# A change to a kernel

A Trainium2 kernel in raw Bass. Each change is traced through the code before it is run; then its result is given, and at the end why.

## The inputs

From the reference program:

~~~python
kernel_name = 'mk_gnn_ffn_d1_gnn_r16_3cc95a'
~~~

The reference program's inputs, by name, type and shape:

~~~text
x: float32 [625, 768]
src: int32 [10000]
dst: int32 [10000]
L0_gnn_W1: float32 [768, 768]
L0_gnn_b1: float32 [768]
L0_gnn_W2: float32 [768, 768]
L0_gnn_b2: float32 [768]
L0_ffn_ln1_g: float32 [768]
L0_ffn_ln1_b: float32 [768]
L0_ffn_ln2_g: float32 [768]
L0_ffn_ln2_b: float32 [768]
L0_ffn_Wq: float32 [12, 768, 64]
L0_ffn_Wk: float32 [12, 768, 64]
L0_ffn_Wv: float32 [12, 768, 64]
L0_ffn_Wp: float32 [768, 768]
L0_ffn_bp: float32 [768]
L0_ffn_Wg: float32 [768, 8]
L0_ffn_W1: float32 [8, 768, 3072]
L0_ffn_b1: float32 [8, 3072]
L0_ffn_W2: float32 [8, 3072, 768]
L0_ffn_b2: float32 [8, 768]
~~~

## The kernel

This version passes the check below. Parts that the changes do not touch are left out, as marked.

~~~python
from contextlib import ExitStack
import concourse.bass as bass
from concourse import mybir
F32 = mybir.dt.float32
F32R = mybir.dt.float32r
BF16 = mybir.dt.bfloat16
F16 = mybir.dt.float16
I32 = mybir.dt.int32
U32 = mybir.dt.uint32
ALU = mybir.AluOpType
ACT = mybir.ActivationFunctionType
AX = mybir.AxisListType.X
N, D = 625, 768
NE = 10000
H, HS = 12, 64
E, DF = 8, 3072
EPS = 1e-5
P = 125
C = N // P
HALF = 314
NP = 2 * HALF
DC = D // 128
HB = D // 2
PAIRS = H // 2
# ... lines 25 to 31 left out
K_OVER = N // CAP
TILES = E + K_OVER
CH = 3 * D
# ... lines 35 to 41 left out
GNN1, GNN2, WV, WQ, WK, WP = range(6)
# ... lines 43 to 45 left out
F_SLOT = (0, 1, 2, 0, 1, 2, 0, 3, 1, 2, 0, 1)
E_SLOT = 2
TURN_X = {16: (0, 1), 19: (2, 3), 22: (4, 5), 25: (6, 7)}
LOW_X = {20: 0, 21: 1, 23: 2, 24: 3, 26: 4, 27: 5, 29: 6, 30: 7, 35: 8, 36: 9}
MEANS_AT = 14
LOW_W = {39: 0, 42: 1, 45: 2, 48: 3, 51: 4, 54: 5, 57: 6, 60: 7}
# ... lines 52 to 57 stand in the diff
def pairs(hi_lo_a, hi_lo_b):
    (ah, al), (bh, bl) = hi_lo_a, hi_lo_b
    return ((ah, bh), (ah, bl), (al, bh))
def build(nc, x, src, dst, gW1, gb1, gW2, gb2, ln1_g, ln1_b, ln2_g, ln2_b,
          Wq, Wk, Wv, Wp, bp, Wg, W1, b1, W2, b2, out):
    ctx = ExitStack()
    with ctx:
        def sb(name, shape, dt, stack=ctx):
            return stack.enter_context(nc.sbuf_tensor(name, shape, dt))
        def sem(name):
            return ctx.enter_context(nc.semaphore(name))
# ... lines 69 to 76 left out
        x1_d = nc.dram_tensor("x1_d", (N, D), F32, kind="Internal").ap()
        xf_d = nc.dram_tensor("xf_d", (N, D), F32, kind="Internal").ap()
        hs_d = nc.dram_tensor("hs_d", ((TILES + 1) * CAP, D), F32, kind="Internal").ap()
        ys_d = nc.dram_tensor("ys_d", ((TILES + 1) * CAP, D), F32, kind="Internal").ap()
        ident = sb("ident", [128, 128], F32)
        cmask = sb("cmask", [P, (C - 1) * P + 126], F32)
        before = sb("before", [P, P], BF16)
# ... lines 84 to 92 left out
        bc = [sb(f"bc{i}", [128, D], F32) for i in range(2)]
# ... lines 94 to 101 left out
        rx = sb("rx", [P, 2, C], F32)
        mv = sb("mv", [P, 2], F32)
        rstd = sb("rstd", [P, 1], F32)
        var = sb("var", [P, C], F32)
        root = sb("root", [P, C], F32)
# ... lines 107 to 116 stand in the diff
        slot1 = sb("slot1", [P, C], I32)
        over = sb("over", [1, 1 + K_OVER], I32)
        raw = [sb(f"raw{i}", [128, CH], F32) for i in range(F_RAWS)]
        whi = [sb(f"whi{i}", [128, CH], F32R) for i in range(F_SLOTS - 1)]
        wlo = [sb(f"wlo{i}", [128, CH], F32R) for i in range(F_SLOTS - 1)]
        RW = region("rw", 2 * CH,
                    [("h0", [P, C, D], F32)],
                    [("whi2", [128, CH], F32R), ("wlo2", [128, CH], F32R)],
                    [("xfb", [P, C, D], F32)])
        h0, xfb = RW["h0"], RW["xfb"]
        whi.append(RW["whi2"])
        wlo.append(RW["wlo2"])
        RB = 7680
        R0 = region("r0", RB,
                    [("S", [P, C, NP], I32), ("ohs", [P, EU, 626], BF16), ("ohd", [P, EU, HALF], BF16)],
                    [("h1h", [P, C, D], F32R), ("h1l", [P, C, D], F32R)],
                    [("xf", [P, C, D], F32), ("n1", [P, C, D], F32)],
                    [("qh", [128, PAIRS, NP], F32R), ("ql", [128, PAIRS, NP], F32R)],
                    [("whi3", [128, CH], F32R), ("wlo3", [128, CH], F32R),
                     ("hs", [128, D], F32), ("hgf", [128, DC, CAP], F32),
                     ("hgh", [128, DC, CAP], F32R), ("hgl", [128, DC, CAP], F32R)])
        R1 = region("r1", RB + 608,
                    [("xTh", [128, DC, NP], F32R), ("xTl", [128, DC, NP], F32R)],
# ... lines 140 to 146 stand in the diff
        R2 = region("r2", RB,
                    [("cint0", [P, C, HALF], I32), ("cint1", [P, C, HALF], I32), ("cint2", [P, C, HALF], I32),
                     ("ei", [P, 2, EC], I32), ("ef", [P, 4, EC], F32), ("iota16", [P, 626], F16)],
                    [("Sh", [P, C, NP], F32R), ("Sl", [P, C, NP], F32R), ("aff1", [128, DC, P], F32)],
                    [("whif", [128, CH], F32R), ("wlof", [128, CH], F32R)],
                    [("kh", [128, PAIRS, NP], F32R), ("kl", [128, PAIRS, NP], F32R)],
                    [("x2", [P, C, D], F32), ("base", [P, C, D], F32)])
        R3 = region("r3", RB,
                    [("xs", [P, C, D], F32), ("tmp", [P, 2, D], F32),
                     ("b1r", [96, 2, 128], F32)],
                    [("vh", [P, C, D], F32R), ("vl", [P, C, D], F32R)],
                    [("n2", [P, C, D], F32), ("h2T", [128, DC, NP], F32)],
# ... lines 159 to 164 left out
        S, ohs, ohd = R0["S"], R0["ohs"], R0["ohd"]
# ... lines 166 to 170 left out
        pr, pT = R1["pr"], (R1["pTh"], R1["pTl"])
# ... lines 172 to 179 left out
        k_ = (R2["kh"], R2["kl"])
# ... lines 181 to 187 left out
        ps = ctx.enter_context(nc.psum_tensor("ps", [128, 8, 512], F32))
        def two(b, rows_=128):
            return ps[0:rows_, b:b + 2, 0:HALF]
        def wide(b, rows_):
            return ps[0:rows_, b:b + 2, 0:HB]
        def halves(t):
            return t.rearrange("p (a b) -> p a b", a=2)
# ... lines 195 to 215 stand in the diff
        s_zero, s_xfst, s_xfld, s_x1ld = (sem(n) for n in ("hs_zeroed", "xf_stored", "xf_back", "x1_back"))
        s_x1st = [sem(f"x1_stored{c}") for c in range(C)]
        s_iota, s_const, s_pool = sem("columns_numbered"), sem("consts_made"), sem("pool_steps")
        s_raw = [sem(f"raw_in{i}") for i in range(RAWS)]
        s_fhi, s_flo = sem("front_hi"), sem("front_lo")
        s_var, s_root = sem("variances_made"), sem("roots_made")
        s_vec, s_act = sem("vector_steps"), sem("scalar_steps")
        s_oh, s_ohused = sem("onehots_made"), sem("onehots_used")
        s_cint = sem("counts_read")
        s_ones, s_big, s_bigs, s_bigi = (sem(n) for n in ("ones_made", "big_marked", "big_summed", "big_known"))
        s_S, s_deg, s_dinv, s_Shi, s_Slo = (sem(n) for n in ("adj_made", "deg_done", "dinv_made", "adj_hi", "adj_lo"))
        s_lsum, s_nmean, s_lsq = sem("rows_summed"), sem("means_made"), sem("squares_summed")
        s_xc, s_xtr, s_xTh, s_xTl, s_xb = sem("x_centred"), sem("x_turned"), sem("xT_hi"), sem("xT_lo"), sem("x_plus_b2")
        s_p1, s_hev, s_h0h, s_h0l = sem("x_transformed"), sem("h0_read"), sem("h0_hi"), sem("h0_lo")
        s_ag0 = sem("first_aggregated")
        s_misc, s_miscev = sem("vectors_turned"), sem("vectors_read")
        s_agg, s_aggh, s_aggl = sem("aggregated"), sem("agg_hi", ), sem("agg_lo")
        s_tb, s_xw, s_t, s_hh, s_hl = sem("hidden_biased"), sem("transformed"), sem("hidden_scaled"), sem("hidden_hi"), sem("hidden_lo")
# ... lines 234 to 243 stand in the diff
        s_scat, s_b2g, s_base2 = sem("tokens_sent"), sem("b2_in"), sem("base_with_b2")
        s_hs0, s_hs, s_hgT, s_hga, s_hgh, s_hgl = (sem(n) for n in (
            "first_tile_in", "tile_in", "tile_turned", "tile_scaled", "tile_hi", "tile_lo"))
        s_used, s_mhi, s_mlo = (sem(n) for n in ("chunks_used", "expert_hi", "expert_lo"))
        s_hidev, s_hidT, s_bia, s_hTh2, s_hTl2 = (sem(n) for n in (
            "hid_read", "hid_turned", "hid_biased", "hidT_hi", "hidT_lo"))
        s_yg = [sem(f"y_back{c}") for c in range(C)]
        s_yev, s_yst, s_ylast, s_zt, s_fin, s_out = (sem(n) for n in (
# ... lines 252 to 271 left out
        USED = {GNN1: (s_p1, C), GNN2: (s_xw, C), WV: (s_pj, C), WQ: (s_pj, C + PAIRS),
                WK: (s_pj, C + 2 * PAIRS), WP: (s_wp, C)}
# ... lines 274 to 280 left out
        def xT_part(t, i):
            c, hf = divmod(i, 2)
# ... lines 283 to 293 left out
        def _(sp):
            sp.dma_start(ei[:, 0, :], edge(src)).then_inc(s_edges, 16)
            sp.dma_start(ei[:, 1, :], edge(dst)).then_inc(s_edges, 16)
            sp.dma_start(xs[:, :, :], tok(x)).then_inc(s_x, 16)
            sp.wait_ge(s_x, 16)
            mats = (gW1, gW2, Wv, Wq, Wk, Wp)
            for n in range(FRONT):
                m, half = divmod(n, 2)
                r = raw[n % F_RAWS]
                if n >= F_RAWS:
                    sp.wait_ge(*split(n - F_RAWS + 1))
                if m in (WQ, WK, WV):
                    for c in range(3):
                        sp.dma_start(wview(r)[:, c, :].rearrange("p (h s) -> p h s", h=H),
                                     head(mats[m])[3 * half + c]).then_inc(s_raw[n % F_RAWS], 16)
                else:
                    sp.dma_start(wview(r), mat(mats[m])[:, 3 * half:3 * half + 3, :]
                                 ).then_inc(s_raw[n % F_RAWS], 16)
            def weights(e, t):
                for n in range(SCH):
                    if not isinstance(t, int) or n >= RAWS:
                        sp.wait_ge(s_mlo, SCH * t + n + 1 - RAWS)
# ... lines 316 to 322 stand in the diff
                                     W1v[e, :, :, n * FW:(n + 1) * FW]).then_inc(s_raw[n % RAWS], 16)
                    else:
                        sp.dma_start(wview(r), W2v[e, :, JW * (n - FCH):JW * (n - FCH + 1), :]
                                     ).then_inc(s_raw[n % RAWS], 16)
            weights(0, 0)
            with sp.Fori(1, E) as t:
                weights(t, t)
            sp.wait_ge(s_route, 1)
            n_over = sp.value_load(over[0:1, 0:1], min_val=0, max_val=K_OVER)
            with sp.Fori(0, K_OVER) as s:
                e = sp.value_load(over[0:1, bass.ds(s + 1, 1)], min_val=0, max_val=E - 1)
                with sp.If(s < n_over):
                    weights(e, s + E)
            for c in range(C):
                sp.wait_ge(s_fin, c + 1)
                sp.dma_start(tok(out)[:, c, :], x2[:, c, :]).then_inc(s_out, 16)
            sp.wait_ge(s_out, 16 * C)
        @block.gpsimd
        def _(g):
# ... lines 342 to 345 left out
            step(gp.memset(ident[:, :], 0.0))
            gp.affine_select(out=ident[:, :], in_=ident[:, :], compare_op=ALU.not_equal, fill=1.0,
                             base=0, pattern=[[-1, 128]], channel_multiplier=1).then_inc(s_const, 1)
            gp.memset(onesb[:, :], 1.0).then_inc(s_const, 1)
            step(gp.memset(cmask[:, :], 0.0))
            gp.affine_select(out=cmask[:, (C - 1) * P:], in_=cmask[:, (C - 1) * P:], compare_op=ALU.is_ge, fill=-1e30,
# ... lines 352 to 357 left out
            step(gp.memset(tri8[:, :, :], float(CAP)))
# ... lines 359 to 365 left out
            for i, a in enumerate((gb1, gb2)):
                g.dma_start(bc[i][0:P, :], row(a).broadcast_to((P, D))).then_inc(s_bc, 16)
            g.wait_ge(s_bc, 32)
            g.wait_ge(s_hl, C)
            for c in range(C):
                gp.tensor_tensor(xs[:, c, :], xs[:, c, :], bc[1][0:P, :], ALU.add).then_inc(s_xb, 1)
            g.wait_ge(s_xb, C)
            g.dma_start(bc[1][0:P, :], row(bp).broadcast_to((P, D))).then_inc(s_bp, 16)
            g.wait_ge(s_bp, 16)
            for c in range(C):
                g.wait_ge(s_n1, c + 1)
                gp.tensor_tensor(xf[:, c, :], xf[:, c, :], bc[1][0:P, :], ALU.add).then_inc(s_xfb, 1)
# ... lines 378 to 380 left out
            g.wait_ge(s_pj, C + 2 * PAIRS)
            g.dma_start(xfb[:, :, :], tok(xf_d)).then_inc(s_xfld, 16)
            g.wait_ge(s_xfld, 16)
            gp.memset(bc[0][:, :], 0.0).then_inc(s_zt, 1)
            g.wait_ge(s_zt, 1)
            for t in range(TILES + 1):
# ... lines 387 to 393 stand in the diff
            g.wait_ge(s_x1ld, 16)
            for c in range(C):
                g.wait_ge(s_x2, c + 1)
                gp.tensor_tensor(base[:, c, :], base[:, c, :], x2[:, c, :], ALU.add).then_inc(s_base, 1)
            g.wait_ge(s_zero, 16 * (TILES + 1 + K_OVER))
# ... lines 399 to 431 left out
        def _(a):
            act = nc.scalar
            def hi(out_, in_, s, func=ACT.Copy):
                act.activation(out_, in_, func).then_inc(s, 1)
# ... lines 436 to 440 left out
            def front(n):
# ... lines 442 to 444 left out
                hi(front_w[F_SLOT[n]][0][:, :], raw[n % F_RAWS][:, :], s_fhi)
            for i, w in enumerate((ln1_g, ln1_b, ln2_g, ln2_b)):
# ... lines 447 to 452 left out
            for c in range(C):
                act.activation(h0[:, c, :], xs[:, c, :], ACT.Identity, accum_out=lsum[:, c:c + 1]).then_inc(s_lsum, 1)
            def centred(c):
                if c >= 2:
                    a.wait_ge(s_xtr, 2 * c - 2)
                act.activation(tmp[:, c % 2, :], xs[:, c, :], ACT.Identity, bias=nmean[:, c:c + 1]).then_inc(s_xc, 1)
# ... lines 459 to 461 left out
            def counts(g):
                a.wait_ge(s_ohused, BOUNDS[g + 1])
                act.activation(cint[g][:, :, :], ps[0:P, 0:C, 0:HALF], ACT.Copy).then_inc(s_cint, 1)
            def h0_out(c):
                a.wait_ge(s_p1, c + 1)
                act.activation(halves(h0[:, c, :]), wide(P1_BANK[c], P), ACT.Copy).then_inc(s_hev, 1)
# ... lines 468 to 480 left out
            for c in range(C):
                act.activation(h0[:, c, :], xs[:, c, :], ACT.Square, bias=nmean[:, c:c + 1],
                               accum_out=lsq[:, c:c + 1]).then_inc(s_lsq, 1)
# ... lines 484 to 489 left out
            act.activation(lnT[:, :], ps[:, 4, 0:4 * DC], ACT.Copy).then_inc(s_miscev, 1)
            act.activation(b1T[:, :], ps[:, 4, 128:320], ACT.Copy).then_inc(s_miscev, 1)
            a.wait_ge(s_S, 2)
            for c in range(C):
                act.activation(Sd[0][:, c, :], S[:, c, :], ACT.Copy).then_inc(s_Shi, 1)
# ... lines 495 to 501 left out
            for c in range(C):
                act.activation(h0p[0][:, c, :], h0[:, c, :], ACT.Identity, scale=rx[:, 1, c:c + 1]).then_inc(s_h0h, 1)
            for c in range(C):
                a.wait_ge(s_t, c + 1)
                hi(h1p[0][:, c, :], tmp[:, c % 2, :], s_hh)
            front(2)
            front(3)
            for m in range(DC):
                a.wait_ge(s_agg, m + 1)
                hi(halves(ag[0][:, m, :]), two(agg_bank(m)), s_aggh)
            front(4)
            def h_turned(c):
# ... lines 514 to 516 left out
                for m in range(DC):
                    act.activation(aff[c % 2][:, m, :], blocks(2 * (c % 2), 128, DC, P)[:, m, :], ACT.Identity,
                                   scale=lnT[:, m:m + 1], bias=lnT[:, DC + m:DC + m + 1]).then_inc(s_aff, 1)
                a.wait_ge(s_aff, DC * (c + 1))
                hi(hT[0][:, :, c * P:(c + 1) * P], aff[c % 2][:, :, :], s_hTh)
            def v_out(c):
                a.wait_ge(s_pj, c + 1)
                a.wait_ge(s_x1st[c], 16)
                hi(v[0][:, c, :].rearrange("p (a b) -> p a b", a=2), wide(4 + 2 * (c % 2), P), s_pjh)
# ... lines 526 to 542 left out
            def pair_out(r, m):
                a.wait_ge(s_pj, C + r * PAIRS + m + 1)
                if not r and not m:
                    a.wait_ge(s_xfst, 16)
                hi(halves((q, k_)[r][0][:, m, :]), two(2 * (m % 2)), s_pjh)
            for r in range(2):
                for m in range(PAIRS):
                    pair_out(r, m)
                    if (r, m) in PAIR_FRONT:
                        front(PAIR_FRONT[r, m])
            front(11)
            def split_hi(n, t):
                if isinstance(t, int) and n < SLOTS:
                    a.wait_ge(*USED[WK if n == 0 else WP])
                else:
# ... lines 558 to 588 stand in the diff
                    act.activation(h2T[:, m, c * P:(c + 1) * P], blocks(0, 128, DC, P)[:, m, :], ACT.Identity,
                                   scale=lnT[:, 2 * DC + m:2 * DC + m + 1],
                                   bias=lnT[:, 3 * DC + m:3 * DC + m + 1]).then_inc(s_h2T, 1)
            for c in range(C):
                root_of()
# ... lines 594 to 599 left out
            act.activation(rt[:, 7, 0:C], rt[:, 6, 0:C], ACT.Exp).then_inc(s_act, 1)
            split_hi(1, 0)
            split_hi(2, 0)
            def tile_in(n_in, n_a):
                a.wait_ge(s_hgT, n_in)
                for m in range(DC):
                    act.activation(hgf[:, m, :], blocks(6, 128, DC, CAP)[:, m, :], ACT.Identity,
                                   scale=lnT[:, 2 * DC + m:2 * DC + m + 1],
                                   bias=lnT[:, 3 * DC + m:3 * DC + m + 1]).then_inc(s_hga, 1)
                a.wait_ge(s_hga, n_a)
                hi(hg[0][:, :, :], hgf[:, :, :], s_hgh)
# ... lines 611 to 614 left out
            def tile(t, first):
                for k in range(SCH):
                    if k == 0:
# ... lines 618 to 622 left out
                        act.activation(ysb[0:CAP, 0:HB], ps[0:CAP, 4, 0:HB], ACT.Copy).then_inc(s_yev, 1)
                    if k + AHEAD < SCH and not (first and k == 0):
                        split_hi(k + AHEAD, t)
                    if 1 <= k <= FCH:
# ... lines 627 to 629 left out
                        act.activation(hid[0:CAP, (k - 1) % 2, :], ps[0:CAP, (k - 1) % 2, 0:FW], ACT.Copy
                                       ).then_inc(s_hidev, 1)
                    if 2 <= k <= FCH + 1:
                        a.wait_ge(s_bia, FCH * t + k - 1)
                        hi(hTT[0][:, JW * (k - 2):JW * (k - 1), :], bia[:, k % 2, :, :], s_hTh2, ACT.Relu)
# ... lines 635 to 646 left out
            act.activation(ysb[0:CAP, 0:HB], ps[0:CAP, 4, 0:HB], ACT.Copy).then_inc(s_yev, 1)
        @block.vector
        def _(d):
            dve = nc.vector
            step = Count(d, s_vec)
            def lo(out_, in_, hi_, s, relu=False):
                if relu:
                    dve.scalar_tensor_tensor(out_, in_, 0.0, hi_, ALU.max, ALU.subtract).then_inc(s, 1)
                else:
                    dve.tensor_tensor(out_, in_, hi_, ALU.subtract).then_inc(s, 1)
# ... lines 657 to 660 left out
            def front_quarter(i):
# ... lines 662 to 664 left out
                cols = slice(k * CH // 4, (k + 1) * CH // 4)
# ... lines 666 to 668 left out
            def rsqrt(in_, by, op, out_, n, per=None):
# ... lines 670 to 672 left out
                else:
                    dve.tensor_scalar(var[:, 0:n], in_, per, by, ALU.mult, op).then_inc(s_var, 1)
# ... lines 675 to 692 left out
            def onehots(i):
# ... lines 694 to 697 left out
                dve.tensor_scalar(ohd[:, j, :], iota16[:, 0:HALF], ef[:, 3, i:i + 1], ef[:, 2, i:i + 1],
                                  ALU.is_equal, ALU.mult).then_inc(s_oh, 1)
# ... lines 700 to 706 left out
            for i in range(EC):
                onehots(i)
                if i == MEANS_AT:
                    d.wait_ge(s_lsum, C)
                    dve.tensor_scalar(nmean[:, :], lsum[:, :], -1.0 / D, None, ALU.mult).then_inc(s_nmean, 1)
# ... lines 712 to 716 left out
                if i == FIRST_COUNTS_AT:
# ... lines 718 to 720 left out
                    for c in range(C):
                        last = dve.tensor_tensor(S[:, c, c * P:(c + 1) * P], S[:, c, c * P:(c + 1) * P],
# ... lines 723 to 737 left out
            dve.tensor_scalar(big[:, 0:1], mv[:, 0:1], float(BIG), None, ALU.is_ge).then_inc(s_big, 1)
            rsqrt(deg, 1.0, ALU.max, dtmp[:, 1, :], C)
            step(dve.tensor_tensor(dinv[:, :], dtmp[:, 0, :], dtmp[:, 1, :], ALU.mult))
            dve.tensor_tensor(rx[:, 1, :], rx[:, 0, :], dinv[:, :], ALU.mult).then_inc(s_dinv, 1)
# ... lines 742 to 744 left out
            for c in range(C):
                d.wait_ge(s_h0h, c + 1)
                dve.scalar_tensor_tensor(h0p[1][:, c, :], h0[:, c, :], rx[:, 1, c:c + 1], h0p[0][:, c, :],
                                         ALU.mult, ALU.subtract).then_inc(s_h0l, 1)
            d.wait_ge(s_bc, 32)
            for c in range(C):
# ... lines 751 to 753 left out
                dve.scalar_tensor_tensor(tmp[:, c % 2, :].rearrange("p (a b) -> p a b", a=2), wide(2 * (c % 4), P),
                                         dinv[:, c:c + 1], bc[0][0:P, :].rearrange("p (a b) -> p a b", a=2),
                                         ALU.mult, ALU.add).then_inc(s_tb, 1)
# ... lines 757 to 763 left out
            for m in range(DC):
                d.wait_ge(s_aggh, m + 1)
                lo(halves(ag[1][:, m, :]), two(agg_bank(m)), halves(ag[0][:, m, :]), s_aggl)
            front(4)
            d.wait_ge(s_xb, C)
            def h_turned(c):
                rows_ = slice(c * P, (c + 1) * P)
                d.wait_ge(s_hTh, c + 1)
                lo(hT[1][:, :, rows_], aff[c % 2][:, :, :], hT[0][:, :, rows_], s_hTl)
            def v_out(c):
                d.wait_ge(s_pjh, c + 1)
                lo(v[1][:, c, :].rearrange("p (a b) -> p a b", a=2), wide(4 + 2 * (c % 2), P),
                   v[0][:, c, :].rearrange("p (a b) -> p a b", a=2), s_pjl)
            for i in range(C + 1):
                if i < C:
                    d.wait_ge(s_xw, i + 1)
                    dve.scalar_tensor_tensor(xs[:, i, :].rearrange("p (a b) -> p a b", a=2), wide(4 + 2 * (i % 2), P),
                                             dinv[:, i:i + 1], xs[:, i, :].rearrange("p (a b) -> p a b", a=2),
                                             ALU.mult, ALU.add).then_inc(s_x1, 1)
                norms = [(1, xf[:, i - 1, :], n1[:, i - 1, :], s_n1)] if i else []
                norms += [(0, xs[:, i, :], xf[:, i, :], s_xf)] if i < C else []
                for k, in_, _, _ in norms:
                    if k == 0:
                        d.wait_ge(s_x1, i + 1)
                    elif i:
                        d.wait_ge(s_xf, i)
                    for half in range(2):
                        ins = dve.bn_stats(stats[:, k, half, :], in_[:, half * HB:(half + 1) * HB])
# ... lines 792 to 798 left out
                rsqrt(mvx[:, k0:k1, 1], EPS, ALU.add, rx[:, 0, k0:k1], k1 - k0)
                for k, in_, out_, s_ in norms:
                    dve.tensor_scalar(out_, in_, mvx[:, k, 0:1], rx[:, 0, k:k + 1], ALU.subtract, ALU.mult
# ... lines 802 to 807 left out
            for i in range(2):
                dve.memset(hT[i][:, :, N:NP].bitcast(F32), 0.0).then_inc(s_pad, 1)
# ... lines 810 to 815 left out
            def pair_out(r, m):
                d.wait_ge(s_pjh, C + r * PAIRS + m + 1)
                lo(halves((q, k_)[r][1][:, m, :]), two(2 * (m % 2)), halves((q, k_)[r][0][:, m, :]), s_pjl)
            for r in range(2):
                for m in range(PAIRS):
                    pair_out(r, m)
                    if (r, m) in PAIR_FRONT:
# ... lines 823 to 873 stand in the diff
            d.wait_ge(s_xfld, 16)
            for c in range(C):
                d.wait_ge(s_wp, c + 1)
                dve.tensor_tensor(x2[:, c, :].rearrange("p (a b) -> p a b", a=2), wide(4 + 2 * (c % 2), P),
                                  xfb[:, c, :].rearrange("p (a b) -> p a b", a=2), ALU.add).then_inc(s_x2, 1)
# ... lines 879 to 887 left out
            for c in range(C):
                last = dve.max(mx8[:, c, :], lg[:, c, :])
            step(last)
            for c in range(C):
                last = dve.max_index(ix8[:, c, :], mx8[:, c, :], lg[:, c, :])
            step(last)
            dve.tensor_tensor(rt[:, 6, 0:C], mx8[:, :, 0], mx8[:, :, 0], ALU.subtract)
# ... lines 895 to 897 left out
            for to in (ohb, ohe):
                last = dve.tensor_tensor(to, iota8[:, :].rearrange("p (o e) -> p o e", o=1).broadcast_to((P, C, E)),
                                         ef5.rearrange("p (c o) -> p c o", o=1).broadcast_to((P, C, E)), ALU.is_equal)
                last.then_inc(s_oh8, 1)
            d.wait_ge(s_oh8, 2)
            d.wait_ge(s_act, 1)
            step(dve.reciprocal(rt[:, 7, 8:8 + C], rt[:, 7, 0:C]))
            dve.tensor_tensor(wtok[:, :], rt[:, 7, 0:C], rt[:, 7, 8:8 + C], ALU.mult)
# ... lines 906 to 921 left out
            step(dve.tensor_tensor(prod, rank8, ohe, ALU.mult))
            dve.reduce_sum(nov, tk, AX)
            step(dve.reduce_sum(rank, prod, AX))
            dve.tensor_tensor(tp[:, :, :], tri8[:, :, :],
                              nov.rearrange("p (o e) -> p o e", o=1).broadcast_to((P, E, E)), ALU.mult)
            step(dve.scalar_tensor_tensor(own, ef5, float(CAP), rank, ALU.mult, ALU.add))
            dve.tensor_scalar(far, rank, float(CAP), None, ALU.is_ge)
            step(dve.reduce_sum(ovb, tp[:, :, :], AX))
            step(dve.tensor_tensor(tp[:, 0, :], ovb, shift8[:, :], ALU.add))
            step(dve.tensor_tensor(prod, ohe, tp[:, 0:1, :].broadcast_to((P, C, E)), ALU.mult))
# ... lines 932 to 951 left out
            for c in range(C):
                d.wait_ge(s_b2g, 16 * C)
                d.wait_ge(s_base, C)
                dve.scalar_tensor_tensor(base[:, c, :], x2[:, c, :], wtok[:, c:c + 1], base[:, c, :],
                                         ALU.mult, ALU.add).then_inc(s_base2, 1)
            def tile(e, t, first):
                for k in range(SCH):
                    if k == 0:
# ... lines 960 to 964 left out
                        dve.tensor_copy(ysb[0:CAP, HB:D], ps[0:CAP, 5, 0:HB]).then_inc(s_yev, 1)
                    if 2 <= k <= FCH + 1:
                        d.wait_ge(s_hidT, FCH * t + k - 1)
                        bcol = b1T[:, bass.ds(e * (DF // 128) + JW * (k - 2), JW)]
                        dve.tensor_tensor(bia[:, k % 2, :, :], blocks(2 + k % 2, 128, JW, CAP),
                                          bcol.rearrange("p (j o) -> p j o", o=1).broadcast_to((128, JW, CAP)),
                                          ALU.add).then_inc(s_bia, 1)
# ... lines 972 to 990 left out
            dve.tensor_copy(ysb[0:CAP, HB:D], ps[0:CAP, 5, 0:HB]).then_inc(s_yev, 1)
            for c in range(C):
                d.wait_ge(s_yg[c], 16)
                dve.scalar_tensor_tensor(x2[:, c, :], x2[:, c, :], wtok[:, c:c + 1], base[:, c, :],
                                         ALU.mult, ALU.add).then_inc(s_fin, 1)
        @block.tensor
        def _(pe):
            mm = nc.tensor.matmul
            def wpart(n, c):
                return [wview(t)[:, c % 3, :] for t in front_w[F_SLOT[n + c // 3]]]
            def rows_product(lhs, n, c, bank, ready=None):
                for m in range(DC):
                    if ready and m in ready:
                        pe.wait_ge(*ready[m])
                    for half in range(2):
                        lp = [t[:, m, c * P:(c + 1) * P] for t in lhs]
                        wp = [t[:, half * HB:(half + 1) * HB] for t in wpart(n, m)]
                        for i, (l, rr) in enumerate(pairs(lp, wp)):
                            ins = mm(ps[0:P, bank + half, 0:HB], l, rr,
                                     start=m == 0 and i == 0, stop=m == DC - 1 and i == 2)
                return ins
# ... lines 1012 to 1023 left out
            def transform(c):
                rows_product(xT, 2 * GNN1, c, P1_BANK[c]).then_inc(s_p1, 1)
# ... lines 1026 to 1069 left out
            mm(ps[0:1, 4, 0:2], big[:, 0:1], onesb[:, 0:2], start=True, stop=True).then_inc(s_bigs, 1)
# ... lines 1071 to 1129 left out
            def turn_n1(c):
# ... lines 1131 to 1133 left out
                for m in range(DC):
                    ins = nc.tensor.transpose(blocks(2 * (c % 2), 128, DC, P)[:, m, :], n1[:, c, m * 128:(m + 1) * 128],
                                              ident[0:P, 0:P])
                ins.then_inc(s_n1T, 1)
            for c in range(C):
                if c >= 2:
                    pe.wait_ge(s_x1, c - 1)
                rows_product(ag, 2 * GNN2, c, 4 + 2 * (c % 2), None if c else {DC - 1: (s_aggl, DC)}).then_inc(s_xw, 1)
# ... lines 1142 to 1145 left out
            for c in range(C):
# ... lines 1147 to 1149 left out
                rows_product(hT, 2 * WV, c, 4 + 2 * (c % 2), None if c else {DC // 2: split(2 * WV + 2)}
# ... lines 1151 to 1154 left out
            for r, w in enumerate((WQ, WK)):
                pe.wait_ge(*split(2 * w + 2))
                for m in range(PAIRS):
                    if r or m >= 2:
                        pe.wait_ge(s_pjl, C + r * PAIRS + m - 1)
                    for half in range(2):
                        for c in range(DC):
                            wp = [t[:, m * 128:(m + 1) * 128] for t in wpart(2 * w, c)]
                            hp = [t[:, c, half * HALF:(half + 1) * HALF] for t in hT]
                            for i, (l, rr) in enumerate(pairs(wp, hp)):
                                ins = mm(ps[:, 2 * (m % 2) + half, 0:HALF], l, rr,
# ... lines 1166 to 1231 stand in the diff
                if c:
                    pe.wait_ge(s_h2T, DC * c)
                for m in range(DC):
                    ins = nc.tensor.transpose(blocks(0, 128, DC, P)[:, m, :], n2[:, c, m * 128:(m + 1) * 128],
                                              ident[0:P, 0:P])
                ins.then_inc(s_n2T, 1)
            def gate_products(c):
                pe.wait_ge(s_h2T, DC * (c + 1))
                for m in range(DC):
                    ins = mm(ps[0:P, 2, c * E:(c + 1) * E], h2T[:, m, c * P:(c + 1) * P], wg[:, m, :],
                             start=m == 0, stop=m == DC - 1)
                return ins
            pe.wait_ge(s_wg, 16)
# ... lines 1245 to 1251 stand in the diff
                    turn_n2(c - 1)
            keep_busy(TURN_BUSY, onesb[:, :], onesb[:, :], 3)
            turn_n2(C - 1)
            gate_products(C - 2)
            gate_products(C - 1).then_inc(s_gate, 1)
# ... lines 1257 to 1259 left out
            for c in range(C):
                for b in range(c + 1):
                    mm(ps[0:P, 3, c * E:(c + 1) * E], before[:, :] if b == c else onesb[:, :], ohb[:, b, :],
                       start=b == 0, stop=b == c)
            for b in range(C):
                ins = mm(ps[0:P, 3, C * E:(C + 1) * E], onesb[:, :], ohb[:, b, :], start=b == 0, stop=b == C - 1)
            ins.then_inc(s_rank, 1)
            def tile_in(came, n_in, n_read):
# ... lines 1268 to 1270 left out
                for m in range(DC):
                    ins = nc.tensor.transpose(blocks(6, 128, DC, CAP)[:, m, :], hs[0:CAP, m * 128:(m + 1) * 128],
                                              ident[0:CAP, 0:CAP])
# ... lines 1274 to 1279 left out
            def tile(t):
                first = isinstance(t, int)
                pe.wait_ge(s_hgl, t + 1)
                def turn_hid(k):
# ... lines 1284 to 1286 left out
                    for j in range(JW):
                        ins = nc.tensor.transpose(blocks(2 + k % 2, 128, JW, CAP)[:, j, :],
                                                  hid[0:CAP, k % 2, j * 128:(j + 1) * 128], ident[0:CAP, 0:CAP])
                    ins.then_inc(s_hidT, 1)
                for k in range(FCH):
# ... lines 1292 to 1295 left out
                    for m in range(DC):
                        wp = [w[i][:, m * FW:(m + 1) * FW] for w in (whi, wlo)]
                        lp = [g_[:, m, :] for g_ in hg]
                        for j, (l, rr) in enumerate(pairs(lp, wp)):
                            ins = mm(ps[0:CAP, k % 2, 0:FW], l, rr, start=m == 0 and j == 0, stop=m == DC - 1 and j == 2)
# ... lines 1301 to 1304 left out
                for k in range(FCH):
# ... lines 1306 to 1308 left out
                    for half in range(2):
# ... lines 1310 to 1330 left out
def kernel(**inputs):
# ... lines 1332 to 1337 left out
    for name in _INS:
        a = _np.ascontiguousarray(inputs[name])
        arrays[f"in_{name}"] = a
        args.append(nc.dram_tensor(f"in_{name}", a.shape, _mybir.dt.from_np(a.dtype), kind="ExternalInput").ap())
# ... lines 1342 to 1345 left out
~~~

## The check

Each version is built for the chip and then run in the instruction-level simulator with its race detector on. The run must end, and the outputs must be finite and agree with the reference within bounds. A version can fail by a data race, a semaphore race, a deadlock, NaN or inf, wrong values, a read of memory that it has not written, or a refusal by the build. The simulator fills memory that was never written with NaN and refuses most reads of bytes that still belong to an earlier tile.

## Change 1, to the kernel above

~~~diff
--- before.py
+++ after.py
@@ -52,6 +52,8 @@
 FIRST_COUNTS_AT = 67
 P1_BANK = (6, 0, 2, 6, 0)
 FILL_BUSY = 8
+STEPS = PAIRS * C
+PRS = 5
 DRAIN_BUSY = 3
 TURN_BUSY = 24
 LOAD_BUSY = 20
@@ -107,10 +109,9 @@
         newt = sb("newt", [P, C], F32)
         dinv = sb("dinv", [P, C], F32)
         dtmp = sb("dtmp", [P, 2, C], F32)
-        negmax = sb("negmax", [P, 2, 1], F32)
-        smax = sb("smax", [P, 2, 1], F32)
-        ssum = sb("ssum", [P, 2, 1], F32)
-        rsum = sb("rsum", [P, 2, 1], F32)
+        negmax = sb("negmax", [P, 4, 1], F32)
+        ssum = sb("ssum", [P, 2, 2], F32)
+        rsum = sb("rsum", [P, 2, 2], F32)
         wtok = sb("wtok", [P, C], F32)
         eidx = sb("eidx", [P, C], I32)
         slot = sb("slot", [P, C], I32)
@@ -140,7 +141,7 @@
                     [("h0h", [P, C, D], F32R), ("h0l", [P, C, D], F32R)],
                     [("agh", [128, DC, NP], F32R), ("agl", [128, DC, NP], F32R)],
                     [("hTh", [128, DC, NP], F32R), ("hTl", [128, DC, NP], F32R), ("aff0", [128, DC, P], F32)],
-                    [("pr", [P, 3, NP - 2], F32), ("pTh", [P, C, NP], F32R), ("pTl", [P, C, NP], F32R)],
+                    [("pr", [P, PRS, NP - 2], F32), ("pTh", [P, 2, C, 2 * P], F32R), ("pTl", [P, 2, C, 2 * P], F32R)],
                     [("raw2", [128, CH], F32), ("raw3", [128, CH], F32),
                      ("hid", [128, 2, FW], F32), ("bia", [128, 2, JW, CAP], F32), ("ysb", [128, D], F32),
                      ("rt", [P, 10, 48], F32), ("tp", [P, E, E], F32)])
@@ -195,21 +196,29 @@
         def blocks(b, rows_, n, width=128):
             flat = ps[0:rows_, b:b + 2, :].rearrange("p a b -> p (a b)")
             return flat[:, 0:n * 128].rearrange("p (n w) -> p n w", w=128)[:, :, 0:width]
-        def turned_parts(u):
-            c, nb = u % C, min(u % C + 1, 4)
-            parts = [(blocks(4 + u % 2, P, nb, P), 0, nb)]
-            if c == 4:
-                parts.append((ps[0:P, 6:7, 384:384 + P], 4, 1))
-            return parts
-        def score_banks(u):
-            h, c = divmod(u, C)
-            return (c + 2 * (h % 2)) % 4
+        def turned_part(u):
+            return ps[0:P, 4:7, :].rearrange("p a b -> p (a b)")[:, 640 * (u % 2):640 * (u % 2 + 1)
+                      ].rearrange("p (n w) -> p n w", w=128)[:, 0:u // 2 % C + 1, 0:P]
+        def pT_part(t, u):
+            return t[:, u // 2 % 2, 0:u // 2 % C + 1, P * (u % 2):P * (u % 2 + 1)]
+        def score_bank(u):
+            c, r = u // 2 % C, u % 2
+            return 2 * r if c == 4 else 2 * (c % 2) + r
         def score_rows(u):
-            b = score_banks(u)
-            if u % C < 4:
+            b = score_bank(u)
+            if u // 2 % C < 4:
                 return ps[0:P, b, :]
             return ps[0:P, b:b + 2, :].rearrange("p a b -> p (a b)")
-        UNITS = H * C
+        def score_cols(u):
+            c = u // 2 % C
+            return (c + 1) * P + (c + 1) % 2
+        def heads_part(u):
+            t, r = divmod(u, 2)
+            return ps[64 * r:64 * r + 64, 7, 250 * (t % 2) + P * r:250 * (t % 2) + P * (r + 1)]
+        def heads_home(h, u):
+            t, r = divmod(u, 2)
+            m, c = divmod(t, C)
+            return h[64 * r:64 * r + 64, m, c * P:(c + 1) * P]
         s_edges, s_x, s_rows, s_b1r, s_wg, s_bc = (sem(n) for n in
                                                    ("edges_in", "x_in", "rows_in", "b1_in", "wg_in", "bias_in"))
         s_bp = sem("bp_in")
@@ -234,10 +243,9 @@
         s_x1, s_xf, s_n1, s_xfb = sem("x1_made"), sem("xf_made"), sem("n1_made"), sem("xf_plus_bp")
         s_n1T, s_aff, s_hTh, s_hTl, s_pad = (sem(n) for n in ("n1_turned", "h_scaled", "hT_hi", "hT_lo", "hT_padded"))
         s_pj, s_pjh, s_pjl = sem("projected"), sem("projected_hi"), sem("projected_lo")
-        s_sc, s_rmx, s_mx, s_ex, s_rs, s_nm = (sem(n) for n in ("scores_done", "max_made", "max_scaled", "exp_made", "sum_inverted", "probs_normed"))
+        s_sc, s_mx, s_ex, s_rs, s_nm = (sem(n) for n in ("scores_done", "max_made", "exp_made", "sum_inverted", "probs_normed"))
         s_tr, s_trh, s_trl, s_pv, s_pvh, s_pvl = (sem(n) for n in (
             "probs_turned", "probs_hi", "probs_lo", "heads_done", "heads_hi", "heads_lo"))
-        s_ptz = sem("probs_padded")
         s_wp, s_x2, s_base, s_n2, s_n2T, s_h2T, s_gate = (sem(n) for n in (
             "attn_projected", "x2_made", "base_made", "n2_made", "n2_turned", "h2T_made", "gates_done"))
         s_slot, s_oh8, s_rank, s_route = sem("rows_chosen"), sem("choice_made"), sem("ranks_done"), sem("routed")
@@ -316,7 +324,7 @@
                     elif n < F_RAWS:
                         sp.wait_ge(*split(FRONT - F_RAWS + n + 1))
                     else:
-                        sp.wait_ge(s_pv, 2 * H)
+                        sp.wait_ge(s_pv, STEPS)
                     r = raw[n % RAWS]
                     if n < FCH:
                         sp.dma_start(r[:, :].rearrange("p (c f) -> p c f", c=DC),
@@ -387,7 +395,7 @@
                 g.dma_start(hs_d[t * CAP:(t + 1) * CAP, :], bc[0][0:CAP, :]).then_inc(s_zero, 16)
             for t in range(E + 1, TILES + 1):
                 g.dma_start(ys_d[t * CAP:(t + 1) * CAP, :], bc[0][0:CAP, :]).then_inc(s_zero, 16)
-            g.wait_ge(s_sc, UNITS)
+            g.wait_ge(s_sc, 2 * STEPS)
             for c in range(C):
                 g.wait_ge(s_x1st[c], 16)
             g.dma_start(base[:, :, :], tok(x1_d)).then_inc(s_x1ld, 16)
@@ -558,31 +566,29 @@
                     a.wait_ge(s_used, SCH * t + n + 1 - SLOTS)
                 a.wait_ge(s_raw[n % RAWS], (SCH // RAWS * 16) * t + FULL[n % RAWS] + 16 * (n // RAWS + 1))
                 hi(whi[n % SLOTS][:, :], raw[n % RAWS][:, :], s_mhi)
+            def exponent(u):
+                n = score_cols(u)
+                a.wait_ge(s_mx, u + 1)
+                act.activation(pr[:, u % PRS, 0:n], pr[:, u % PRS, 0:n], ACT.Exp, bias=negmax[:, u % 4, :],
+                               scale=-1.0, accum_out=ssum[:, u // 2 % 2, u % 2:u % 2 + 1]).then_inc(s_ex, 1)
             def turned(u):
-                h, c = divmod(u, C)
                 a.wait_ge(s_tr, u + 1)
-                if u == 0:
-                    a.wait_ge(s_ptz, 1)
-                elif c == 0 and h or c == 2 and h:
-                    a.wait_ge(s_pv, 2 * h - 1 + c // 2)
-                for place, b0, nb in turned_parts(u):
-                    ins = act.activation(pT[0][:, b0:b0 + nb, c * P:(c + 1) * P], place, ACT.Copy)
-                ins.then_inc(s_trh, 1)
-            def head_out(h):
-                r0 = 64 * (h % 2)
-                a.wait_ge(s_pv, 2 * h + 2)
-                hi(halves(q[0][r0:r0 + 64, h // 2, :]), ps[r0:r0 + 64, 6:8, 0:HALF], s_pvh)
-            for i in range(UNITS + 5):
-                if 3 <= i < UNITS + 3:
-                    turned(i - 3)
-                if i < UNITS:
-                    c = i % C
-                    n = (c + 1) * P + (c + 1) % 2
-                    a.wait_ge(s_mx, i + 1)
-                    act.activation(pr[:, i % 3, 0:n], pr[:, i % 3, 0:n], ACT.Exp, bias=negmax[:, i % 2, :],
-                                   scale=float(D) ** -0.5, accum_out=ssum[:, i % 2, :]).then_inc(s_ex, 1)
-                if i >= 9 and (i - 9) % C == 0:
-                    head_out((i - 9) // C)
+                if u >= 4:
+                    a.wait_ge(s_pv, u // 2 - 1)
+                hi(pT_part(pT[0], u), turned_part(u), s_trh)
+            def heads_out(t):
+                a.wait_ge(s_pv, t + 1)
+                for u in (2 * t, 2 * t + 1):
+                    hi(heads_home(q[0], u), heads_part(u), s_pvh)
+            for i in range(STEPS + 3):
+                if i < STEPS:
+                    exponent(2 * i)
+                    exponent(2 * i + 1)
+                if 1 <= i <= STEPS:
+                    turned(2 * i - 2)
+                    turned(2 * i - 1)
+                if 2 <= i < STEPS + 2:
+                    heads_out(i - 2)
             def h2_turned(c):
                 a.wait_ge(s_n2T, c + 1)
                 for m in range(DC):
@@ -823,51 +829,44 @@
                         front(PAIR_FRONT[r, m])
             front(11)
             d.wait_ge(s_pj, 2 * PAIRS + C)
-            for i in range(2):
-                for b in range(1, C, 2):
-                    dve.memset(pT[i][:, b, b * P - 1:b * P].bitcast(F32), 0.0)
-                last = dve.memset(pT[i][:, :, N:NP].bitcast(F32), 0.0)
-            last.then_inc(s_ptz, 1)
+            def maximum(u):
+                n, c = score_cols(u), u // 2 % C
+                d.wait_ge(s_sc, u + 1)
+                if u >= PRS:
+                    d.wait_ge(s_tr, u - PRS + 1)
+                dve.tensor_tensor_reduce(pr[:, u % PRS, 0:n], score_rows(u)[:, 0:n],
+                                         cmask[:, (C - 1 - c) * P:(C - 1 - c) * P + n], -(float(D) ** -0.5), 1e38,
+                                         ALU.add, ALU.min, negmax[:, u % 4, :]).then_inc(s_mx, 1)
+            def normed(u):
+                n = (u // 2 % C + 1) * P
+                dve.tensor_scalar(pr[:, u % PRS, 0:n], pr[:, u % PRS, 0:n], rsum[:, u // 2 % 2, u % 2:u % 2 + 1], None,
+                                  ALU.mult).then_inc(s_nm, 1)
             def turned(u):
-                c = u % C
                 d.wait_ge(s_trh, u + 1)
-                cols = slice(c * P, (c + 1) * P)
-                for place, b0, nb in turned_parts(u):
-                    ins = dve.tensor_tensor(pT[1][:, b0:b0 + nb, cols], place,
-                                            pT[0][:, b0:b0 + nb, cols], ALU.subtract)
-                ins.then_inc(s_trl, 1)
-            def head_out(h):
-                r0 = 64 * (h % 2)
-                d.wait_ge(s_pvh, h + 1)
-                lo(halves(q[1][r0:r0 + 64, h // 2, :]), ps[r0:r0 + 64, 6:8, 0:HALF],
-                   halves(q[0][r0:r0 + 64, h // 2, :]), s_pvl)
-            for i in range(UNITS + 6):
-                if i < UNITS:
-                    c = i % C
-                    n = (c + 1) * P + (c + 1) % 2
-                    d.wait_ge(s_sc, i + 1)
-                    if i >= 3:
-                        d.wait_ge(s_tr, i - 2)
-                    dve.tensor_tensor_reduce(pr[:, i % 3, 0:n], score_rows(i)[:, 0:n],
-                                             cmask[:, (C - 1 - c) * P:(C - 1 - c) * P + n], 1.0, -1e38,
-                                             ALU.add, ALU.max, smax[:, i % 2, :]).then_inc(s_rmx, 1)
-                if i >= 10 and i % C == 0:
-                    head_out(i // C - 2)
-                if 1 <= i <= UNITS:
-                    d.wait_ge(s_ex, i)
-                    dve.reciprocal(rsum[:, i % 2, :], ssum[:, (i - 1) % 2, :]).then_inc(s_rs, 1)
-                if i < UNITS:
-                    d.wait_ge(s_rmx, i + 1)
-                    dve.tensor_scalar(negmax[:, i % 2, :], smax[:, i % 2, :], -(float(D) ** -0.5), None,
-                                      ALU.mult).then_inc(s_mx, 1)
-                if 3 <= i < UNITS + 3:
-                    turned(i - 3)
-                if 1 <= i <= UNITS:
-                    d.wait_ge(s_rs, i)
-                    n = ((i - 1) % C + 1) * P
-                    dve.tensor_scalar(pr[:, (i - 1) % 3, 0:n], pr[:, (i - 1) % 3, 0:n], rsum[:, i % 2, :], None,
-                                      ALU.mult).then_inc(s_nm, 1)
-            d.wait_ge(s_pv, 2 * H)
+                lo(pT_part(pT[1], u), turned_part(u), pT_part(pT[0], u), s_trl)
+            def heads_out(t):
+                for u in (2 * t, 2 * t + 1):
+                    d.wait_ge(s_pvh, u + 1)
+                    lo(heads_home(q[1], u), heads_part(u), heads_home(q[0], u), s_pvl)
+            maximum(0)
+            maximum(1)
+            for i in range(STEPS + 3):
+                if i + 1 < STEPS:
+                    maximum(2 * i + 2)
+                    maximum(2 * i + 3)
+                if 1 <= i <= STEPS:
+                    turned(2 * i - 2)
+                if i < STEPS:
+                    d.wait_ge(s_ex, 2 * i + 2)
+                    dve.reciprocal(rsum[:, i % 2, :], ssum[:, i % 2, :]).then_inc(s_rs, 1)
+                    d.wait_ge(s_rs, i + 1)
+                    normed(2 * i)
+                    normed(2 * i + 1)
+                if 1 <= i <= STEPS:
+                    turned(2 * i - 1)
+                if 2 <= i < STEPS + 2:
+                    heads_out(i - 2)
+            d.wait_ge(s_pv, STEPS)
             def split_lo(n, t):
                 d.wait_ge(s_mhi, SCH * t + n + 1)
                 lo(wlo[n % SLOTS][:, :], raw[n % RAWS][:, :], whi[n % SLOTS][:, :], s_mlo)
@@ -1166,66 +1165,63 @@
                                          start=c == 0 and i == 0, stop=c == DC - 1 and i == 2)
                     ins.then_inc(s_pj, 1)
             pe.wait_ge(s_pjl, 2 * PAIRS + C - 1)
-            def scores(u):
-                h, c = divmod(u, C)
-                r0, m = 64 * (h % 2), h // 2
-                n = (c + 1) * P + (c + 1) % 2
-                if u >= 3:
-                    pe.wait_ge(s_rmx, u - 2)
-                elif u == 2:
+            def scores(t):
+                m, c = divmod(t, C)
+                n = score_cols(2 * t)
+                if t == 1:
                     pe.wait_ge(s_pjl, 2 * PAIRS + C)
-                b = score_banks(u)
+                elif c == 4:
+                    pe.wait_ge(s_mx, 2 * t)
+                elif c == 0 and t:
+                    pe.wait_ge(s_mx, 2 * t - 1)
+                elif t >= 2:
+                    pe.wait_ge(s_mx, 2 * t - 2)
                 for a0, a1 in ((0, min(n, 512)), (512, n)):
                     if a1 <= a0:
                         continue
-                    bank = b + a0 // 512
-                    qp = [t[r0:r0 + 64, m, c * P:(c + 1) * P] for t in q]
-                    kp = [t[r0:r0 + 64, m, a0:a1] for t in k_]
-                    for i, (l, rr) in enumerate(pairs(qp, kp)):
-                        ins = mm(ps[0:P, bank, 0:a1 - a0], l, rr, start=i == 0, stop=i == 2)
-                ins.then_inc(s_sc, 1)
+                    for i in range(3):
+                        for r in range(2):
+                            qp = [t_[64 * r:64 * r + 64, m, c * P:(c + 1) * P] for t_ in q]
+                            kp = [t_[64 * r:64 * r + 64, m, a0:a1] for t_ in k_]
+                            l, rr = pairs(qp, kp)[i]
+                            ins = mm(ps[0:P, score_bank(2 * t + r) + a0 // 512, 0:a1 - a0], l, rr,
+                                     start=i == 0, stop=i == 2)
+                            if i == 2 and a1 == n:
+                                ins.then_inc(s_sc, 1)
             def turn(u):
                 pe.wait_ge(s_nm, u + 1)
                 if u >= 2:
                     pe.wait_ge(s_trl, u - 1)
-                for place, b0, nb in turned_parts(u):
-                    for b in range(nb):
-                        ins = nc.tensor.transpose(place[:, b, :],
-                                                  pr[:, u % 3, (b0 + b) * P:(b0 + b + 1) * P], ident[0:P, 0:P])
+                for b in range(u // 2 % C + 1):
+                    ins = nc.tensor.transpose(turned_part(u)[:, b, :], pr[:, u % PRS, b * P:(b + 1) * P], ident[0:P, 0:P])
                 ins.then_inc(s_tr, 1)
-            def values(h, half):
-                m = h // 2
-                pe.wait_ge(s_trl, C * h + (C if half else 3))
-                if h:
-                    pe.wait_ge(s_pvl, h)
-                parts = []
-                for b in range(C):
-                    t0 = max(b * P - b % 2, half * HALF)
-                    t1 = (half + 1) * HALF
-                    if t0 < t1:
-                        vp = [t[:, b, m * 128:(m + 1) * 128] for t in v]
-                        pp = [t[:, b, t0:t1] for t in pT]
-                        parts += [(t0, l, rr) for l, rr in pairs(vp, pp)]
-                parts = parts[0:2] + parts[3:] + parts[2:3]
-                for i, (t0, l, rr) in enumerate(parts):
-                    ins = mm(ps[:, 6 + half, t0 - half * HALF:HALF], l, rr, start=i == 0, stop=i == len(parts) - 1)
+            def values(t):
+                m, c = divmod(t, C)
+                pe.wait_ge(s_trl, 2 * t + 2)
+                if t >= 2:
+                    pe.wait_ge(s_pvl, 2 * t - 2)
+                for b in range(c + 1):
+                    vp = [t_[:, b, m * 128:(m + 1) * 128] for t_ in v]
+                    pp = [t_[:, t % 2, b, :] for t_ in pT]
+                    for i, (l, rr) in enumerate(pairs(vp, pp)):
+                        ins = mm(ps[:, 7, 250 * (t % 2):250 * (t % 2) + 250], l, rr, start=b == 0 and i == 0,
+                                 stop=b == c and i == 2)
                 ins.then_inc(s_pv, 1)
             scores(0)
-            for i in range(UNITS + 4):
-                if i + 1 < UNITS:
+            for i in range(STEPS + 2):
+                if i + 1 < STEPS:
                     scores(i + 1)
-                    if i < 4:
+                    if i < 2:
                         keep_busy(FILL_BUSY, k_[0][:, 0, 0:128], k_[0][:, 0, 0:512])
-                if i >= 6 and (i - 6) % C == 0:
-                    values((i - 6) // C, 0)
-                if i >= UNITS:
+                if i >= STEPS:
                     keep_busy(DRAIN_BUSY, v[0][:, 0, 0:128], v[0][:, 0, 0:512], 0)
-                if 2 <= i < UNITS + 2:
-                    turn(i - 2)
-                if i >= 8 and (i - 8) % C == 0:
-                    values((i - 8) // C, 1)
-            pe.wait_ge(s_pvl, H - 2)
-            pe.wait_ge(s_trl, UNITS)
+                if 1 <= i <= STEPS:
+                    turn(2 * i - 2)
+                    turn(2 * i - 1)
+                if i >= 2:
+                    values(i - 2)
+            pe.wait_ge(s_pvl, 2 * (STEPS - C))
+            pe.wait_ge(s_trl, 2 * STEPS)
             pe.wait_ge(*split(FRONT))
             def turn_n2(c):
                 pe.wait_ge(s_n2, c + 1)
@@ -1245,7 +1241,7 @@
             for c in range(C):
                 if c >= 2:
                     pe.wait_ge(s_x2, c - 1)
-                rows_product(q, 2 * WP, c, 4 + 2 * (c % 2), None if c else {DC - 1: (s_pvl, H)}).then_inc(s_wp, 1)
+                rows_product(q, 2 * WP, c, 4 + 2 * (c % 2), None if c else {DC - 1: (s_pvl, 2 * STEPS)}).then_inc(s_wp, 1)
                 if c >= 2:
                     gate_products(c - 2)
                 if c >= 1:
~~~

### Trace

1. Hunks in order.
- Constants: `STEPS` = 30, `PRS` = 5.
- `negmax` gets 4 slots; `ssum`, `rsum` become [P,2,2]; `smax` goes.
- R1: `pr` [P,5,626]; `pTh`, `pTl` [P,2,5,250].
- PSUM helpers: `turned_part` spans banks 4 to 6, `score_bank` 0 to 3, `heads_part` bank 7.
- `s_rmx` and `s_ptz` go.
- SP waits `s_pv` 30; Pool waits `s_sc` 60.
- ACT: `exponent`, `turned`, `heads_out`.
- DVE: `maximum`, `normed`, `turned`, `heads_out`; pad memsets go.
- PE: `scores`, `turn`, `values` per step t; final waits `s_pvl` 50, `s_trl` 60, `s_pvl` 60.

2. Space. R1 is `RB + 608` = 8288. The new group is 5·626 + 2·(2·5·250) = 8130 words. The old group was 1878 + 6280 = 8158, so it shrinks. `negmax`, `ssum` and `rsum` grow by a few bytes.

3. PSUM geometry. `turned_part(u)` starts at flat column `640 * (u % 2)` over `ps[0:P, 4:7, :]`, 512 words per bank.
- Even u: blocks at 0, 128, 256, 384 (bank 4) and 512 (bank 5, only c=4).
- Odd u: blocks at 640, 768, 896 (bank 5) and 1024, 1152 (bank 6).
No block crosses a bank edge. Odd units always use bank 5; even units use it when c=4, that is u = 8, 18, ..., 58. All cover partitions 0 to 124, every quadrant.

4. Can PE write bank 5 while another engine reads it? At i=5, t=4, PE runs `turn(8)` then `turn(9)`.
- `turn(8)` waits `s_nm >= 9` and `s_trl >= 7`, that is DVE `turned(6)`. It writes banks 4 and 5.
- Unit 7 lives at 640 to 1149, banks 5 and 6. Its readers are ACT `turned(7)` and DVE `turned(7)`.
- DVE order at i=4: `turned(6)`, reciprocal, `normed(8)`, `normed(9)`, `turned(7)`. `s_nm` reaches 9 before DVE `turned(7)` is issued.
- PE order at i=4: `turn(6)`, `turn(7)`, `values(2)` waiting `s_trl >= 6`. At i=5: `scores(6)` has c=1 and waits `s_mx >= 10`, which is `maximum(9)` at DVE i=3. Neither reaches `s_trl` 8.
So the block-4 transpose of `turn(8)` (columns 512 to 636, bank 5) has no order against the DVE read of unit 7 (columns 640 onward, bank 5). The Trainium skill, "PSUM — Partial Sum Buffer", states that two engines on one bank and quadrant collide even at disjoint columns. This is an unordered bank conflict.

5. The next unit repeats it. `turn(9)` waits `s_nm >= 10` and `s_trl >= 8` and writes 640 to 1276. ACT `turned(8)` waits only `s_tr >= 9` and `s_pv >= 3`, then reads block 4 in bank 5. Nothing makes `turn(9)` wait for `s_trh` 9. Also ACT `turned(8)` and `turned(9)` meet DVE: DVE `turned(8)` reads bank 5 after `s_trh >= 9`, while ACT `turned(9)` reads bank 5 after `s_tr >= 10` alone. The same pattern returns at u = 18 up to 58.

6. Bank 7. `values(t)` writes `ps[:, 7, 250*(t%2): +250]` on all 128 partitions.
- `values(1)` waits `s_trl >= 4` only, and has no `s_pvl` wait since t < 2.
- ACT `heads_out(0)` waits `s_pv >= 1` and reads bank 7 columns 0 to 249, at ACT i=2, after `turned(2)`, `turned(3)`.
- DVE at i=2 runs `turned(3)` (raising `s_trl` to 4), then `heads_out(0)`, reading bank 7.
So PE may start `values(1)` at i=3 once `s_trl` is 4, just as DVE reads bank 7. The earlier PE items at i=3 are `scores(4)` (`s_mx >= 8`), `turn(4)`, `turn(5)` (`s_nm >= 6`, `s_trl >= 4`). `maximum(7)` is issued at DVE i=2 before `heads_out(0)`, as is `normed(5)`. None of these orders PE behind DVE `heads_out(0)`. In the middle, `values(t)` waits `s_pvl >= 2t-2`, covering step t-2 but not step t-1, whose columns share the bank. The conflict arises on every step from t=1, earlier than step 4's. The old code waited `s_pvl >= h` for the immediately preceding head. Within `heads_out`, both ACT and DVE read unit 2t on partitions 0 to 63 and unit 2t+1 on 64 to 127; DVE's read of each unit waits for ACT's (`s_pvh >= u+1`), and DVE's read of unit 2t and ACT's read of unit 2t+1 are in different quadrants, so they are clean. The accumulation itself is sound: matmuls run in order and each group opens with `start`.

7. Score banks. t=0: banks 0, 1; t=1: 2, 3; t=2: 0, 1, waiting `s_mx >= 2`; t=3: 2, 3, waiting `s_mx >= 4`; t=4: 0-1 and 2-3, waiting `s_mx >= 8`, all earlier readers done. t=5 (c=0) writes 0, 1 and waits `s_mx >= 9`, unit 8, the reader of banks 0-1. t=6 writes 2, 3 after `s_mx >= 10`, unit 9. Each reuse is covered. The two row tiles (r=0, 1) write different banks. `s_sc` rises twice per step, r=0 first, in matmul order, reaching 60.

8. Deadlock? DVE i=1 runs `maximum(5)`, waiting `s_tr >= 1`. `turn(0)` needs `s_nm >= 1` from DVE i=0, and PE reaches it after `scores(2)` (`s_mx >= 2`). DVE i=2: `maximum(6)` needs `scores(3)` (`s_mx >= 4`, met) and `s_tr >= 2`; `maximum(7)` needs `s_tr >= 3`, `turn(2)`, which waits `s_trl >= 1` from DVE i=1, already past. At DVE i=3, `maximum(8)` needs `scores(4)`, which needs `s_mx >= 8` from i=2 and `values(0)` ahead of it (`s_trl >= 2`). ACT `turned(4)` waits `s_pv >= 1`, met. Counts end at `s_pv` 30, `s_trl` 60, `s_pvl` 60, equal to the waits. No cycle forms on these trips.

9. Small SBUF buffers. `negmax` slot u%4: `maximum(4)` follows the DVE i=0 wait `s_ex >= 2`, past `exponent(0)`. `ssum` slot 0: `exponent(4)` waits `s_mx >= 5`, issued after DVE's `s_rs >= 1` wait. `rsum` slot 0 is rewritten at i=2, after `maximum(7)` waited `s_tr >= 3`, which implies `s_nm >= 3`. `pr` slot u%5 is held by `s_tr >= u-4`. `pT` slot: ACT `turned(u)` waits `s_pv >= u//2 - 1`, the `values` two steps back. `values(t)` reads blocks 0 to c, 250 columns, all written by both units, so the removed memsets leave no gap. `heads_home` overwrites `q` columns whose only reader in the `STEPS` loops is `scores(t)`, finished through the chain.

10. Arithmetic. `maximum` stores -(s+mask)·scale with a min reduction; `exponent` computes exp(-x + min), which is the softmax numerator, provided `tensor_tensor_reduce` scales before reducing; the Trainium skill does not say. `keep_busy` and its default bank are left out.

11. Weighing. Space, counts and SBUF reuse close. The bank 7 conflict between `values(1)` and `heads_out(0)` lacks an order on every schedule and comes first; the bank 5 conflicts at c=4 follow. The bytes are disjoint, so a detector tracking addresses alone would let the version through, and that is the main chance of a pass. The forecast is a data race by PSUM bank conflict.

Verdict before the run: it fails with a data race (chance of passing: 30 in 100).

### Result

The version failed with a data race.

~~~text
PsumBankConflict: PSUM bank conflict (core 0): PE WRITE(ps) and the earlier Activation READ(ps) both use PSUM bank 7, partitions 0-31, and nothing orders them: the earlier instruction is Activation instruction #151 and engine PE is only synchronized with Activation instructions through #150.
Prior Instruction I-931 : ACT Activation wait:S[heads_done]>=1 out=[dt.float32r@qh_set:[[3768, 64], [1, 125]]] in=[dt.float32@ps_set+3584:[[4096, 64], [1, 125]], 0, 1, 0] func=ActivationFunctionType.Copy  update:S[heads_hi]++1
Current Instruction I-5983 :  PE Matmult wait:S[probs_lo]>=4 out=[dt.float32@ps_set+3834:[[4096, 128], [1, 250]]] in=[dt.float32r@pTh_set+1250:[[2500, 125], [1, 250]], dt.float32r@vh_set:[[3840, 125], [1, 128]]] start_tensor_calc=True stop_tensor_calc=False tile_size=(128, 128) tile_position=(0, 0) 
~~~

## Trying a fix

Step 6 found this. The message's Activation #151 is `heads_out(0)` reading bank 7; the PE matmul at probs_lo >= 4 opens `values(1)`. `values(t)` must wait for `s_pvl` 2t. Steps 4 and 5 name the same slip on bank 5, mended by waiting `s_trl` u where c is 4.

~~~diff
--- before.py
+++ after.py
@@ -1192,5 +1192,5 @@
                 pe.wait_ge(s_nm, u + 1)
                 if u >= 2:
-                    pe.wait_ge(s_trl, u - 1)
+                    pe.wait_ge(s_trl, u if u // 2 % C == 4 else u - 1)
                 for b in range(u // 2 % C + 1):
                     ins = nc.tensor.transpose(turned_part(u)[:, b, :], pr[:, u % PRS, b * P:(b + 1) * P], ident[0:P, 0:P])
@@ -1199,6 +1199,6 @@
                 m, c = divmod(t, C)
                 pe.wait_ge(s_trl, 2 * t + 2)
-                if t >= 2:
-                    pe.wait_ge(s_pvl, 2 * t - 2)
+                if t:
+                    pe.wait_ge(s_pvl, 2 * t)
                 for b in range(c + 1):
                     vp = [t_[:, b, m * 128:(m + 1) * 128] for t_ in v]
~~~

Both readers of bank 7 finish step t-1 before `values(t)` writes, and bank 5 is free before units 8, 9, 18, 19 and on. The waits could deadlock, but `heads_out(t - 1)` and `turned(u - 1)` on DVE need only PE work issued before the new waits: `turned(8)` follows `maximum(13)`, which needs `s_tr` 9, raised by `turn(8)`. The left-out bank of `keep_busy` and the arithmetic of `tensor_tensor_reduce` remain the risks; a pass is likely. Chance of passing: 83 in 100.

The patched version passed the check.

The run confirms that the version passes with both waits in place; it was not run on a chip. The patch cures the bank 7 fault, and by the code the bank 5 one too, though neither hunk was tested alone. It gives up the overlap of `values(t)` with the reads of step t-1, so the alternating columns no longer buy one, and that of `turn(u)` with DVE `turned(u - 1)` at c=4. The bank that `keep_busy` writes stands in left-out lines, so the print cannot settle that risk; the check found no fault there.

## Why change 1 failed

The rule, from the Trainium skill, "PSUM — Partial Sum Buffer", and matched by the message: two engines may not use one bank and quadrant at once, even at disjoint columns. A chip would be harmed when the two overlap: `PSUM_COLLISION` and wrong reads. Before the change `values` waited `pe.wait_ge(s_pvl, h)` for the previous head, and blocks 0 to 3 of neighbouring units stood in banks `4 + u % 2`, with the fifth block of c=4 in bank 6.

The trace in hindsight. Step 6 decided it: `values(1)` against `heads_out(0)` in bank 7. It traced mainly the DVE reader; the message names an ACT read, unordered for the same reason. Step 3's "Odd units always use bank 5; even units use it when c=4" holds. Two details are loose: step 4's unit 7 ends at column 1148, not 1149, and step 5's "after `s_tr >= 10` alone" leaves out ACT `turned(9)`'s wait `s_pv >= 3`, which does not order it behind DVE `turned(8)`. The result settles step 11's doubt: the detector tracks banks, not only bytes. The bank 5 conflicts of steps 4 and 5 were never reported, because the failing run stopped first at bank 7 and the patched version orders both. Step 10 left open whether `tensor_tensor_reduce` scales before it reduces; the patched version keeps those lines and its outputs agree with the reference, which bears that reading out in the simulator. The pass also bears out the counts and waits of steps 7 to 9.

To carry over. When a change alternates column ranges within one PSUM bank as a double buffer, check that each matmul or transpose into that bank is ordered, by its own wait or through earlier ones, after every ACT and DVE read of the immediately preceding step on the same quadrants, and that ACT and DVE reads there are ordered against each other, since disjoint columns do not separate the accesses.
